# A change to a kernel

A Trainium2 kernel in raw Bass. Each change is traced through the code before it is run; then its result is given, and at the end why.

## The inputs

From the reference program:

~~~python
kernel_name = 'mk_flamingo_gated_d1_seqx_r4_17a505'
~~~

The reference program's inputs, by name, type and shape:

~~~text
x: float32 [8, 112, 256]
ctx_1024: float32 [8, 375, 256]
g_xattn: float32 [1]
g_ffn: float32 [1]
L0_ffn_gate_w: float32 [8, 256]
L0_ffn_gate_b: float32 [8]
L0_ffn_w1: float32 [8, 1024, 256]
L0_ffn_b1: float32 [8, 1024]
L0_ffn_w2: float32 [8, 256, 1024]
L0_ffn_b2: float32 [8, 256]
~~~

## The kernel

This version passes the check below. Parts that the changes do not touch are left out, as marked.

~~~python
from contextlib import ExitStack
import concourse.bass as bass
from concourse import mybir
P = 128
ALU = mybir.AluOpType
ACT = mybir.ActivationFunctionType
AX_X = mybir.AxisListType.X
F32 = mybir.dt.float32
BF16 = mybir.dt.bfloat16
F16 = mybir.dt.float16
I32 = mybir.dt.int32
U32 = mybir.dt.uint32
EPS = 1e-5
B, S, D = 8, 112, 256
CTX = 375
E, H = 8, 1024
TOKENS = B * S
KD, KH = D // P, H // P
CC, CR = 3, CTX // 3
SPARE = P - CR
CT = KD * CC * P
DL = D + 2 * E
CW = CT + CC * DL
ROW = D + 4
MEAN, VAR, RSTD, VEPS, X0 = 0, 1, 2, 3, 4
RAW = X0 + D
SL = S + E
CHUNKS = TOKENS // P
WARM = 10
AHEAD = 4
EARLY = 3
# ... lines 32 to 38 stand in the diff
NOWHERE = 65536.0
def gated_cross_attention_moe(nc, x, x_rest, ctx, small, w1t, w2t, b2, out):
    x2_dram = nc.dram_tensor("x2_rows", (TOKENS, ROW), F32, kind="Internal").ap()
    with ExitStack() as stack:
        def sb(name, shape, dt=F32):
            return stack.enter_context(nc.sbuf_tensor(name, shape, dt))
        def ps(name, shape):
            return stack.enter_context(nc.psum_tensor(name, shape, F32))
        def sem(name):
            return stack.enter_context(nc.semaphore(name))
        w1 = sb("w1", [P, E, KD * H])
        w2 = sb("w2", [P, E, KH * D])
        b2b = sb("b2b", [P, E * D])
        smalls = sb("smalls", [P, SMALL])
        gw, gb = smalls[:, 0:KD * E], smalls[:, KD * E:(KD + 1) * E]
        b1, gates = smalls[:, (KD + 1) * E:SMALL - 2], smalls[:, SMALL - 2:SMALL]
        tg = sb("tg", [P, 2])
        region = sb("region", [P, B * CW])
        cxs = region[:, :].rearrange("p (b n) -> p b n", b=B)
        cxT, cx = cxs[:, :, 0:CT], cxs[:, :, CT:CW]
        hid = region[:, 0:2 * H].rearrange("p (q n) -> p q n", q=2)
        hidT = region[:, 2 * H:4 * H].rearrange("p (q k n) -> p q k n", q=2, k=KH)
# ... lines 61 to 74 stand in the diff
        stats = sb("stats", [P, 6])
        stats2 = sb("stats2", [P, 6])
        mv = sb("mv", [P, B, 5])
# ... lines 78 to 80 left out
        ident = sb("ident", [P, P])
        tri = sb("tri", [P, S], BF16)
        ones = sb("ones", [P, P], BF16)
        iota_r = sb("iota_r", [P, P], BF16)
# ... lines 85 to 91 left out
        idw = sb("idw", [P, B])
        upto = sb("upto", [P, C, C])
        lg = sb("lg", [P, B, E])
        cand = sb("cand", [P, B, E])
        mx = sb("mx", [P, B])
        first = sb("first", [P, B])
# ... lines 98 to 104 stand in the diff
        base = sb("base", [P, B], I32)
        key = sb("key", [P, B])
        pick_r = sb("pick_r", [P, B, P], BF16)
# ... lines 108 to 110 left out
        from_row0 = sb("from_row0", [P, C], U32)
        to_row0 = sb("to_row0", [P, C], U32)
        empty0 = sb("empty0", [P, C])
# ... lines 114 to 117 left out
        flags = sb("flags", [P, C, MAX_OVER])
# ... lines 119 to 121 left out
        before = sb("before", [P, MAX_OVER, C])
        before_n = sb("before_n", [P, MAX_OVER, C])
        ej = sb("ej", [P, MAX_OVER])
        sj = sb("sj", [P, MAX_OVER])
        cj = sb("cj", [P, MAX_OVER])
# ... lines 127 to 144 stand in the diff
        cx_in = [sem(f"cx_in{b}") for b in range(B)]
        w1_in = [sem(f"w1_in{e}") for e in range(E)]
        w2_in = [sem(f"w2_in{e}") for e in range(E)]
        pool_step = sem("pool_step")
        ident_ok, gmean_ok, consts_ok = sem("ident_ok"), sem("gmean_ok"), sem("consts_ok")
        still_ok, gw_sum_ok = sem("still_ok"), sem("gw_sum_ok")
        tg_ok, veps_ok = sem("tg_ok"), sem("veps_ok")
        s1_ok, stats_ok, rstd_ok, xn_ok = sem("s1_ok"), sem("stats_ok"), sem("rstd_ok"), sem("xn_ok")
        xnT_done, xnT_ok = sem("xnT_done"), sem("xnT_ok")
        sc_done, gel_ok = sem("sc_done"), sem("gel_ok")
# ... lines 155 to 167 stand in the diff
        tok0_done, rows0_ok, to_rows0_ok = sem("tok0_done"), sem("rows0_ok"), sem("to_rows0_ok")
        picks_ok, tok_done, tok_read = sem("picks_ok"), sem("tok_done"), sem("tok_read")
        rows_ok, ctrl_ok = sem("rows_ok"), sem("ctrl_ok")
        cnt_read = sem("cnt_read")
        first_in = [sem("first_in0"), sem("first_in1")]
# ... lines 173 to 175 left out
        xgn_ok, xgT_done, xgT_ok = sem("xgn_ok"), sem("xgT_done"), sem("xgT_ok")
        h_done = sem("h_done")
        h0_ok, h1_ok = sem("h0_ok"), sem("h1_ok")
        hT_done = sem("hT_done")
        hTa_ok, hTd_ok = sem("hTa_ok"), sem("hTd_ok")
        y_done, base_ok, o_ok = sem("y_done"), sem("base_ok"), sem("o_ok")
# ... lines 182 to 184 left out
        def _(sp):
# ... lines 186 to 191 left out
            def load_expert(e):
                sp.dma_start(w1[:, e, :], w1t[e]).then_inc(w1_in[e], 16)
                sp.dma_start(w2[:, e, :], w2t[e]).then_inc(w2_in[e], 16)
# ... lines 195 to 202 left out
            sp.dma_start(x2[:, HEAD:B, :], x_rest).then_inc(x_in[3], 16)
# ... lines 204 to 207 left out
                load_context(b)
            load_expert(0)
# ... lines 210 to 222 stand in the diff
            pool.wait_ge(pool_step, 1)
            pool.affine_select(out=ident[:], in_=ident[:], compare_op=ALU.not_equal, fill=1.0, base=0,
                               pattern=[[-1, P]], channel_multiplier=1).then_inc(ident_ok, 1)
            pool.memset(g_mean[:], 1.0 / D).then_inc(gmean_ok, 1)
            pool.memset(power[:], -0.5).then_inc(pool_step, 1)
            pool.memset(eps[:], EPS).then_inc(pool_step, 1)
            pool.wait_ge(pool_step, 3)
# ... lines 230 to 235 left out
            def of_x(b):
                pool.wait_ge(stats_ok, b + 1)
                inverse_std(mv[0:S, b, :]).then_inc(rstd_ok, 1)
            def std_of_x(b):
                pool.wait_ge(rstd_ok, b + 1)
                pool.tensor_tensor(mv[0:S, b, 4:5], mv[0:S, b, 3:4], mv[0:S, b, 2:3], ALU.mult).then_inc(std_ok, 1)
            def of_x2(b):
                pool.wait_ge(stats2_ok, b + 1)
                inverse_std(x2[0:S, b, MEAN:X0]).then_inc(rstd2_ok, 1)
            def pick(b, group):
# ... lines 246 to 258 stand in the diff
            for b in range(2):
# ... lines 260 to 265 stand in the diff
                               pattern=[[1, S]], channel_multiplier=-1).then_inc(consts_ok, 1)
            pool.iota(iota_r[:], [[1, P]], base=0, channel_multiplier=0,
                      allow_small_or_imprecise_dtypes=True).then_inc(consts_ok, 1)
            pool.iota(iota_e[:], [[-1, E]], base=E, channel_multiplier=0,
                      allow_small_or_imprecise_dtypes=True).then_inc(consts_ok, 1)
            pool.iota(iota_c[:], [[-1, C]], base=C, channel_multiplier=0,
                      allow_small_or_imprecise_dtypes=True).then_inc(pool_step, 1)
# ... lines 273 to 280 left out
            pool.iota(idw[:], [[S, B]], base=1, channel_multiplier=1,
                      allow_small_or_imprecise_dtypes=True).then_inc(consts_ok, 1)
            pool.iota(row_1[:], [[0, 1]], base=1, channel_multiplier=1,
                      allow_small_or_imprecise_dtypes=True).then_inc(consts_ok, 1)
            pool.memset(upto[:], 1.0).then_inc(pool_step, 1)
            pool.wait_ge(pool_step, 7)
            pool.memset(iota_c0[:, 0:1], float(E)).then_inc(consts_ok, 1)
            pool.memset(iota_c0[:, 1:2], -1.0).then_inc(consts_ok, 1)
# ... lines 289 to 295 stand in the diff
                of_x2(b)
                if b < 2:
                    of_x(b + 6)
                    std_of_x(b + 6)
# ... lines 300 to 319 stand in the diff
                    bounds_check=TOKENS - 1, oob_is_err=False)
            def scatter(rows, idx):
                return pool.indirect_dma_start(
                    out=out, out_offset=bass.IndirectOffsetOnAxis(ap=idx, axis=0), in_=rows, in_offset=None,
# ... lines 324 to 330 stand in the diff
                gather(xg[:, j, :], from_row0[:, j:j + 1]).then_inc(landed, 16)
            pool.wait_ge(rows_ok, 1)
            pool.wait_ge(ctrl_ok, 1)
            n_over = pool.value_load(ctrl[0:1, 2 * MAX_OVER:2 * MAX_OVER + 1], min_val=0, max_val=MAX_OVER)
# ... lines 335 to 363 left out
        def _(act):
# ... lines 365 to 388 left out
            def gate_share(b):
                scored = sc_ps[b % 2][0:CR, 0:CC * SL].rearrange("p (c n) -> p c n", c=CC)
                act.wait_ge(cx_in[b], 16)
                act.activation(cx[0:CR, b, :].rearrange("p (c n) -> p c n", c=CC)[:, :, D:D + E], scored[:, :, S:SL],
                               ACT.Copy).then_inc(cg_ok, 1)
            def x_share(b):
                act.wait_ge(at_done, b + 1)
                act.wait_ge(std_ok, b + 1)
                act.activation(x2[0:S, b, RAW:ROW + E], at_ps[b % 2][0:S, D + E:DL], ACT.Copy,
                               scale=mv[0:S, b, 4:5]).then_inc(xl_ok, 1)
# ... lines 399 to 415 stand in the diff
            xnT_copy(0)
            xnT_copy(1)
# ... lines 418 to 420 left out
            for b in range(B):
                if b + 1 < B:
                    spare_rows(b + 1)
                if b + 2 < B:
                    xnT_copy(b + 2)
# ... lines 426 to 439 stand in the diff
                for k in pairs:
                    act.wait_ge(hT_done, 4 * j + k + 1)
# ... lines 442 to 450 stand in the diff
                    j = 2 * t + q
                    relu(j, q, j - 1)
                    xgT_copy(j + 1, 1 - q)
            relu(E, 0, E - 1)
            def h0_copy(m, q):
                act.wait_ge(h_done, 2 * m + 1)
                act.activation(hid[:, q, 0:H // 2], h_ps[0][:], ACT.Copy).then_inc(h0_ok, 1)
# ... lines 458 to 475 left out
        def _(dve):
# ... lines 477 to 483 left out
            def norm_x(b):
                dve.wait_ge(rstd_ok, b + 1)
                dve.tensor_scalar(xn[0:S, b, :], x2[0:S, b, X0:RAW], mv[0:S, b, 0:1], mv[0:S, b, 2:3],
                                  ALU.subtract, ALU.mult).then_inc(xn_ok, 1)
            def centre_gates(q):
                dve.wait_ge(gm_done, 1)
                dve.tensor_tensor(xnT[:, q, :].rearrange("p (k n) -> p k n", k=KD)[:, :, S:SL],
# ... lines 491 to 510 stand in the diff
                    dve.wait_ge(stats2_ok, b)
                dve.bn_stats(stats2[0:S, :], x2[0:S, b, X0:RAW]).then_inc(s2_ok, 1)
            def join_x2(b):
                dve.wait_ge(s2_ok, b + 1)
                dve.bn_aggr(x2[0:S, b, MEAN:MEAN + 2], stats2[0:S, :]).then_inc(stats2_ok, 1)
            def residual(b):
                add_attention(b)
                stats_x2(b)
# ... lines 519 to 530 stand in the diff
            def largest(b, n, group):
                dve.wait_ge(lg_ok, b + n)
                dve.tensor_reduce(mx[0:S, b:b + n], lg[0:S, b:b + n], AX_X, ALU.max).then_inc(mx_ok, 1)
            def candidates(b, n, group):
                dve.wait_ge(mx_ok, group)
                for c in range(b, b + n):
                    dve.scalar_tensor_tensor(out=cand[0:S, c, :], in0=lg[0:S, c, :], scalar=mx[0:S, c:c + 1],
                                             in1=iota_e[0:S, :], op0=ALU.is_equal, op1=ALU.mult).then_inc(cand_ok, 1)
            def first_one(b, n, group):
                dve.wait_ge(cand_ok, b + n)
                dve.tensor_reduce(first[0:S, b:b + n], cand[0:S, b:b + n], AX_X, ALU.max).then_inc(first_ok, 1)
            def one_hot(b, n, group):
                dve.wait_ge(first_ok, group)
                classes = iota_c0 if b < EARLY else iota_c
# ... lines 545 to 553 stand in the diff
                largest(b, n, group)
# ... lines 555 to 578 stand in the diff
            stats_x(0)
            dve.wait_ge(small_in, 16)
            dve.tensor_tensor(gw_sum[:], gw[:, 0:E], gw[:, E:KD * E], ALU.add).then_inc(gw_sum_ok, 1)
# ... lines 582 to 591 left out
            stats_x(5)
            norm_x(4)
# ... lines 594 to 636 stand in the diff
                instruction.then_inc(dve_step, 1)
                steps[0] += 1
# ... lines 639 to 648 stand in the diff
                step(dve.tensor_tensor(before[:], over_upto[:].unsqueeze(1).to_broadcast([P, MAX_OVER, C]),
                                       iota_j[:].unsqueeze(2).to_broadcast([P, MAX_OVER, C]), ALU.is_le))
                step(dve.tensor_reduce(ej[:], before[:], AX_X, ALU.add))
                step(dve.tensor_tensor(before_n[:], before[:], over[:].unsqueeze(1).to_broadcast([P, MAX_OVER, C]),
                                       ALU.mult))
# ... lines 654 to 687 left out
            def norm_block(j, q, rows, later=True):
                if later:
                    dve.wait_ge(xgT_done, j - 1)
                dve.tensor_scalar(xgn[:, q, :], rows[:, X0:ROW], rows[:, MEAN:MEAN + 1], rows[:, RSTD:RSTD + 1],
                                  ALU.subtract, ALU.mult).then_inc(xgn_ok, 1)
            def relu_pair(j, q, e, k):
                dve.wait_ge(hT_done, 4 * j + k + 1)
                for r in range(2):
                    dve.tensor_scalar(hidT[:, q, 2 * k + r, :], hT_ps[k][:, r * P:(r + 1) * P],
                                      b1[:, bass.ds(e * KH + 2 * k + r, 1)], 0.0, ALU.add,
                                      ALU.max).then_inc(hTd_ok, 1)
            def relu(j, q, e):
# ... lines 700 to 725 stand in the diff
            with dve.Fori(0, E // 2 - 2) as t:
                for r in range(2):
                    j = 2 * t + r + 1
                    relu(j + 1, r, j)
# ... lines 730 to 781 left out
        def _(pe):
            def turn_xn(b):
# ... lines 784 to 786 left out
                for k in range(KD):
                    mm = pe.transpose(xnT_ps[:, k * S:(k + 1) * S], xn[0:S, b, k * P:(k + 1) * P], ident[0:S, 0:S])
                mm.then_inc(xnT_done, 1)
            def scores(b):
# ... lines 791 to 794 left out
                for c in range(CC):
                    for k in range(KD):
                        mm = pe.matmul(sc_ps[b % 2][:, c * SL:(c + 1) * SL],
# ... lines 798 to 800 left out
            def attend(b):
# ... lines 802 to 805 left out
                for c in range(CC):
                    mm = pe.matmul(at_ps[b % 2][0:S, 0:DL], gel[:, b % 2, c * S:(c + 1) * S],
# ... lines 808 to 810 left out
            def same_batch(b, n, **flags):
                return pe.matmul(ranks(b)[0:S, b * C:(b + n) * C], tri[0:S, :], flat[:, b * C:(b + n) * C], **flags)
            def running(b, n, **flags):
                pe.wait_ge(cum_ok, b + n - 1)
                return pe.matmul(ranks(b)[0:S, b * C:(b + n) * C], ones[0:S, 0:S],
                                 cum[0:S].rearrange("p b e -> p (b e)")[:, b * C:(b + n) * C], **flags)
# ... lines 817 to 850 stand in the diff
                    if part % 2 == 1:
                        mm.then_inc(hT_done, 1)
            def down(j, q, e, parts=range(KH), y=y_ps):
                for part in parts:
                    pe.wait_ge((hTa_ok, hTd_ok)[part // 2 % 2], 4 * j + part // 4 * 2 + part % 2 + 1)
                    mm = pe.matmul(y[:, 0:D], hidT[:, q, part, :], w2[:, e, part * D:(part + 1) * D],
                                   start=(part == 0), stop=(part == KH - 1))
                if part == KH - 1:
                    mm.then_inc(y_done, 1)
# ... lines 860 to 873 left out
            keep_warm(2)
            pe.wait_ge(gwc_ok, 2)
# ... lines 876 to 933 stand in the diff
                down(j, j % 2, j - 1)
            def up_over(m, q, e, later=True):
                pe.wait_ge(xgT_ok, BLOCKS + m + 1)
                for n, read in enumerate((h0_ok, h1_ok)):
                    if later:
                        pe.wait_ge(read, m)
                    for k in range(KD):
                        mm = pe.matmul(h_ps[n][:], xgT[:, q, k * P:(k + 1) * P],
# ... lines 942 to 944 left out
            def turn_hidden(m, q):
# ... lines 946 to 949 left out
                for k in range(KH // 2):
                    for r in range(2):
                        mm = pe.transpose(hT_ps[k][:, r * P:(r + 1) * P],
# ... lines 953 to 1029 left out
~~~

## The check

Each version is built for the chip and then run in the instruction-level simulator with its race detector on. The run must end, and the outputs must be finite and agree with the reference within bounds. A version can fail by a data race, a semaphore race, a deadlock, NaN or inf, wrong values, a read of memory that it has not written, or a refusal by the build. The simulator fills memory that was never written with NaN and refuses most reads of bytes that still belong to an earlier tile.

## Change 1, to the kernel above

~~~diff
--- before.py
+++ after.py
@@ -32,7 +32,8 @@
 HEAD = 3
 C = E + 1
 BLOCKS = C
-MAX_OVER = CHUNKS - 1
+MAX_OVER = CHUNKS
+SMALL_BLOCK = 64
 SLOTS = MAX_OVER * C
 SMALL = KD * E + E + E * KH + 2
 LEAST = -3.4e38
@@ -61,14 +62,16 @@
         xg = region[:, 4 * H:4 * H + (BLOCKS + 2) * ROW].rearrange("p (j n) -> p j n", j=BLOCKS + 2)
         xgn = region[:, 7 * H:7 * H + 2 * D].rearrange("p (q n) -> p q n", q=2)
         xgT = region[:, 7 * H + 2 * D:7 * H + 4 * D].rearrange("p (q n) -> p q n", q=2)
-        xn2 = w2[:, E - 1, 0:EARLY * D].rearrange("p (b n) -> p b n", b=EARLY)
         gel = w1[:, E - 1, 0:2 * CC * S].rearrange("p (q n) -> p q n", q=2)
-        pick_x = w1[:, E - 1, H:H + EARLY * P].rearrange("p (b n) -> p b n", b=EARLY)
+        yT = w1[:, E - 1, 2 * CC * S:2 * CC * S + KD * SMALL_BLOCK]
+        pick_s = w1[:, E - 1, H:H + EARLY * SMALL_BLOCK].rearrange("p (b n) -> p b n", b=EARLY)
+        pick_x = w1[:, E - 1, H + EARLY * SMALL_BLOCK:H + EARLY * SMALL_BLOCK + (B - EARLY) * P]
+        pick_x = pick_x.rearrange("p (b n) -> p b n", b=B - EARLY)
         xn = w1[:, E - 2, 0:B * D].rearrange("p (b n) -> p b n", b=B)
+        xn2 = xn
         x2 = sb("x2", [P, B, ROW + E])
         xnT = w2[:, E - 1, H:H + 2 * KD * SL].rearrange("p (q n) -> p q n", q=2)
-        g_mean = sb("g_mean", [P, P])
-        still = sb("still", [P, P])
+        g_mean, still = w2[:, E - 1, 0:P], w2[:, E - 1, P:2 * P]
         gw_sum = sb("gw_sum", [P, E])
         pick_r0 = sb("pick_r0", [P, B, P], F16)
         pick_e0 = sb("pick_e0", [P, B, C], F16)
@@ -98,7 +101,10 @@
         oh = sb("oh", [P, B, C], BF16)
         rk = sb("rk", [P, B, C])
         rank = sb("rank", [P, B])
-        is_e0 = sb("is_e0", [P, EARLY])
+        is_e0 = sb("is_e0", [P, B])
+        far = sb("far", [P, EARLY])
+        cnt = sb("cnt", [P, C])
+        cnt_add = sb("cnt_add", [P, C])
         cum = sb("cum", [P, B, C], BF16)
         rank_i = sb("rank_i", [P, B], I32)
         rmod = sb("rmod", [P, B])
@@ -127,18 +133,22 @@
         ctrl = sb("ctrl", [P, 2 * MAX_OVER + 1], I32)
         banks = [ps(f"bank{i}", [P, 512]) for i in range(8)]
         xnT_ps, rk_ps = banks[0], banks[7]
-        xg0_ps = [banks[2], banks[0]]
+        xs_ps = banks[2]
+        x1_ps = [banks[4], banks[7]]
+        hTs_ps = [banks[5], banks[2], banks[3], banks[0]]
         at_ps = banks[3:5]
         gm_ps = banks[7]
         sc_ps = [banks[1], banks[5]]
-        tok0_ps, tok_ps = banks[0], banks[1]
+        tok_ps = banks[1]
+        tok0_ps = tok_ps[:, 256:256 + C]
         cnt_ps = tok_ps[:, 2 * SLOTS:2 * SLOTS + C]
         h_ps = banks[0:2]
         hT_ps = banks[2:6]
         y_ps, xgT_ps = banks[6], banks[7]
+        yT_ps, ys_ps = banks[6], banks[0]
         y_over_ps = banks[7]
         def ranks(b):
-            return {3: banks[6], 6: banks[1], B - 1: banks[6]}.get(b, rk_ps)
+            return {EARLY: banks[6], 6: banks[1]}.get(b, rk_ps)
         x_in = [sem("x_in0"), sem("x_in1"), sem("x_in2"), sem("x_in3")]
         small_in, b2_in = sem("small_in"), [sem("b2_in0"), sem("b2_in1")]
         cxT_in = [sem("cxT_in0"), sem("cxT_in1"), sem("cxT_in2")]
@@ -155,13 +165,15 @@
         at_done, x2_ok = sem("at_done"), sem("x2_ok")
         s2_ok, stats2_ok, rstd2_ok, xn2_ok = sem("s2_ok"), sem("stats2_ok"), sem("rstd2_ok"), sem("xn2_ok")
         gm_done, gwc_ok = sem("gm_done"), sem("gwc_ok")
-        cg_ok, xl_ok, spare_ok, last_l_ok = sem("cg_ok"), sem("xl_ok"), sem("spare_ok"), sem("last_l_ok")
+        cg_ok, xl_ok, spare_ok = sem("cg_ok"), sem("xl_ok"), sem("spare_ok")
         x2_stored = sem("x2_stored")
         dve_step = sem("dve_step")
         lg_ok, mx_ok, cand_ok = sem("lg_ok"), sem("mx_ok"), sem("cand_ok")
         first_ok, oh_ok, is_e0_ok, empty0_ok = sem("first_ok"), sem("oh_ok"), sem("is_e0_ok"), sem("empty0_ok")
         rk_done, rank_read, rank_ok = sem("rk_done"), sem("rank_read"), sem("rank_ok")
-        pick_x_ok, picks0_ok, placed = sem("pick_x_ok"), sem("picks0_ok"), sem("placed")
+        pick_s_ok, picks0_ok, placed = sem("pick_s_ok"), sem("picks0_ok"), sem("placed")
+        pick_mid_ok, pick_end_ok, yT_done, yT_ok = sem("pick_mid_ok"), sem("pick_end_ok"), sem("yT_done"), sem("yT_ok")
+        rank0_ok, far_ok, cnt_ok = sem("rank0_ok"), sem("far_ok"), sem("cnt_ok")
         pick_last_ok, place_last_ok, cnt_done = sem("pick_last_ok"), sem("place_last_ok"), sem("cnt_done")
         cum_ok = sem("cum_ok")
         std_ok, half_done, half_ok = sem("std_ok"), sem("half_done"), sem("half_ok")
@@ -210,13 +222,14 @@
             sp.dma_start(b2b[:, 0:D], b2[0:D].partition_broadcast(P)).then_inc(b2_in[0], 16)
             load_expert(1)
             sp.wait_ge(xnT_done, B)
-            sp.wait_ge(xgT_done, 1)
-            sp.wait_ge(first_in[1], 16)
+            sp.wait_ge(xgT_done, 2)
             sp.wait_ge(xg_in[0], 16)
             load_expert(2)
             sp.dma_start(b2b[:, D:E * D], b2[D:E * D].partition_broadcast(P)).then_inc(b2_in[1], 16)
-            for e in range(3, E):
+            for e in range(3, E - 1):
                 load_expert(e)
+            sp.wait_ge(y_done, 1)
+            load_expert(E - 1)
         @block.gpsimd
         def _(pool):
             pool.memset(ident[:], 0.0).then_inc(pool_step, 1)
@@ -246,13 +259,18 @@
                 pool.wait_ge(rank_ok, group)
                 pool.tensor_scalar(pick_r0[0:S, b, :], iota_r[0:S, :], rank[0:S, b:b + 1], None,
                                    ALU.is_equal).then_inc(picks0_ok, 1)
+            def pick_expert_0(b):
+                pool.wait_ge(rank_ok, 2)
+                pool.wait_ge(is_e0_ok, 3)
+                pool.tensor_scalar(pick_x[0:S, b - EARLY, :], iota_r[0:S, :], rank[0:S, b:b + 1], is_e0[0:S, b:b + 1],
+                                   ALU.is_equal, ALU.mult).then_inc(pick_mid_ok, 1)
             def place():
-                n = B - 1
-                pool.wait_ge(oh_ok, 5)
+                n = B - 2
+                pool.wait_ge(oh_ok, 3)
                 pool.tensor_tensor(pick_e0[0:S, 0:n, :], oh[0:S, 0:n, :],
                                    idw[0:S, 0:n].unsqueeze(2).to_broadcast([S, n, C]), ALU.mult).then_inc(placed, 1)
             def running_count(b):
-                pool.wait_ge(oh_ok, max(1, b - 2))
+                pool.wait_ge(oh_ok, 1 if b <= EARLY else 2 if b == EARLY + 1 else 3)
                 if b >= 2:
                     pool.wait_ge(cum_ok, b - 1)
                 pool.tensor_tensor(cum[0:S, b, :], cum[0:S, b - 1, :], oh[0:S, b - 1, :], ALU.add).then_inc(cum_ok, 1)
@@ -260,6 +278,8 @@
                 of_x(b)
             for b in range(2):
                 std_of_x(b)
+            of_x(2)
+            std_of_x(2)
             pool.memset(ones[:], 1.0).then_inc(pool_step, 1)
             pool.wait_ge(pool_step, 4)
             pool.affine_select(out=tri[:], in_=ones[:, 0:S], compare_op=ALU.is_gt, fill=0.0, base=0,
@@ -289,7 +309,10 @@
             pool.affine_select(out=upto[:], in_=upto[:], compare_op=ALU.is_ge, fill=0.0, base=0,
                                pattern=[[1, C], [-1, C]], channel_multiplier=0).then_inc(consts_ok, 1)
             pool.memset(cum[:, 0, :], 0.0).then_inc(consts_ok, 1)
-            for b in range(2, 6):
+            pool.memset(cnt_add[:], 0.0).then_inc(pool_step, 1)
+            pool.wait_ge(pool_step, 8)
+            pool.memset(cnt_add[:, 0:1], float(P - SMALL_BLOCK)).then_inc(consts_ok, 1)
+            for b in range(3, 6):
                 of_x(b)
                 std_of_x(b)
             for b in range(4):
@@ -300,20 +323,20 @@
             for b in range(1, EARLY + 1):
                 running_count(b)
             of_x2(4)
+            pick(0, 1)
+            pick(1, 1)
             running_count(4)
-            pick(0, 1)
+            pick(2, 1)
             of_x2(5)
-            pick(1, 1)
-            pick(2, 1)
             running_count(5)
             running_count(6)
+            place()
             of_x2(6)
             of_x2(7)
-            pick(3, 2)
-            pick(4, 2)
-            running_count(7)
-            place()
-            pick(5, 3)
+            for b in range(EARLY, 6):
+                pick_expert_0(b)
+            for b in range(EARLY, 6):
+                pick(b, 2)
             def gather(to, idx):
                 return pool.indirect_dma_start(
                     out=to, out_offset=None, in_=x2_dram, in_offset=bass.IndirectOffsetOnAxis(ap=idx, axis=0),
@@ -324,7 +347,7 @@
                     bounds_check=TOKENS - 1, oob_is_err=False)
             pool.wait_ge(x2_stored, 16 * B)
             pool.wait_ge(rows0_ok, 1)
-            for j in (1, 2, 0, *range(3, BLOCKS)):
+            for j in (2, 0, 1, *range(3, BLOCKS)):
                 if j >= 4:
                     pool.wait_ge(xg_in[j % 2], 16 * (j // 2 - 1))
                 landed = first_in[j] if j < 2 else xg_in[j % 2]
@@ -399,17 +422,29 @@
             def store_x2(b):
                 act.wait_ge(rstd2_ok, b + 1)
                 act.dma_start(x2_dram[b * S:(b + 1) * S, :], x2[0:S, b, 0:ROW]).then_inc(x2_stored, 16)
-            def expert_0():
+            def pick_early():
                 act.wait_ge(is_e0_ok, 1)
                 for b in range(EARLY):
                     act.wait_ge(picks0_ok, b + 1)
-                    act.activation(pick_x[0:S, b, :], pick_r0[0:S, b, :], ACT.Copy,
-                                   scale=is_e0[0:S, b:b + 1]).then_inc(pick_x_ok, 1)
+                    act.activation(pick_s[0:S, b, :], pick_r0[0:S, b, 0:SMALL_BLOCK], ACT.Copy,
+                                   scale=is_e0[0:S, b:b + 1]).then_inc(pick_s_ok, 1)
+            def small_copy():
+                act.wait_ge(xgT_done, 1)
+                act.activation(xgT[:, 0, 0:KD * SMALL_BLOCK], xs_ps[:, 0:KD * SMALL_BLOCK], ACT.Copy).then_inc(xgT_ok, 1)
+            def small_relu(k):
+                act.wait_ge(hT_done, k + 1)
+                for part in (2 * k, 2 * k + 1):
+                    act.activation(hidT[:, 0, part, 0:SMALL_BLOCK],
+                                   hTs_ps[k][:, part % 2 * SMALL_BLOCK:(part % 2 + 1) * SMALL_BLOCK], ACT.Relu,
+                                   bias=b1[:, part:part + 1]).then_inc((hTa_ok, hTd_ok)[k % 2], 1)
+            def yT_copy():
+                act.wait_ge(yT_done, 1)
+                act.activation(yT, yT_ps[:, 0:KD * SMALL_BLOCK], ACT.Copy).then_inc(yT_ok, 1)
             def first_halves():
                 act.wait_ge(half_done, 1)
-                act.activation(xgT[:, 0, 0:P], xg0_ps[0][:, 0:P], ACT.Copy).then_inc(half_ok, 1)
-                act.wait_ge(xgT_done, 1)
-                act.activation(xgT[:, 0, P:2 * P], xg0_ps[1][:, 0:P], ACT.Copy).then_inc(xgT_ok, 1)
+                act.activation(xgT[:, 1, 0:P], x1_ps[0][:, 0:P], ACT.Copy).then_inc(half_ok, 1)
+                act.wait_ge(xgT_done, 2)
+                act.activation(xgT[:, 1, P:2 * P], x1_ps[1][:, 0:P], ACT.Copy).then_inc(xgT_ok, 1)
             def xgT_copy(j, q, turned=xgT_ps):
                 act.wait_ge(xgT_done, j + 1)
                 act.activation(xgT[:, q, :], turned[:, 0:D], ACT.Copy).then_inc(xgT_ok, 1)
@@ -426,14 +461,19 @@
                 if b + 1 < B:
                     gelu(b + 1)
                     gate_share(b + 1)
-                    x_share(b)
                 if b == B - 2:
-                    expert_0()
+                    pick_early()
+                x_share(b)
                 if b >= 1:
                     store_x2(b - 1)
-                if b == B - 1:
-                    first_halves()
+            small_copy()
+            small_relu(0)
+            small_relu(1)
             store_x2(B - 1)
+            small_relu(2)
+            small_relu(3)
+            yT_copy()
+            first_halves()
             def relu(j, q, e, later=True, pairs=(0, 2)):
                 if later:
                     act.wait_ge(y_done, j - 1)
@@ -442,9 +482,7 @@
                     for r in range(2):
                         act.activation(hidT[:, q, 2 * k + r, :], hT_ps[k][:, r * P:(r + 1) * P], ACT.Relu,
                                        bias=b1[:, bass.ds(e * KH + 2 * k + r, 1)]).then_inc((hTa_ok, hTd_ok)[k % 2], 1)
-            relu(0, 0, 0, later=False, pairs=range(4))
-            xgT_copy(1, 1)
-            relu(1, 1, 0, later=False)
+            relu(1, 1, 0, later=False, pairs=range(4))
             xgT_copy(2, 0)
             with act.Fori(1, E // 2) as t:
                 for q in range(2):
@@ -491,20 +529,10 @@
                                   gw.rearrange("p (k e) -> p k e", k=KD),
                                   gm_ps[:, 0:E].unsqueeze(1).to_broadcast([P, KD, E]), ALU.subtract).then_inc(gwc_ok, 1)
             def add_attention(b):
-                n = D + E if b < B - 1 else D
                 dve.wait_ge(at_done, b + 1)
-                if b < B - 1:
-                    dve.wait_ge(xl_ok, b + 1)
-                dve.scalar_tensor_tensor(out=x2[0:S, b, X0:X0 + n], in0=at_ps[b % 2][0:S, 0:n], scalar=tg[0:S, 0:1],
-                                         in1=x2[0:S, b, X0:X0 + n], op0=ALU.mult, op1=ALU.add).then_inc(x2_ok, 1)
-            def add_last_logits():
-                b = B - 1
-                dve.wait_ge(std_ok, B)
-                dve.tensor_scalar(x2[0:S, b, RAW:ROW + E], at_ps[b % 2][0:S, D + E:DL], mv[0:S, b, 4:5], None,
-                                  ALU.mult).then_inc(xl_ok, 1)
-                dve.wait_ge(xl_ok, B)
-                dve.scalar_tensor_tensor(out=x2[0:S, b, RAW:ROW + E], in0=at_ps[b % 2][0:S, D:D + E], scalar=tg[0:S, 0:1],
-                                         in1=x2[0:S, b, RAW:ROW + E], op0=ALU.mult, op1=ALU.add).then_inc(last_l_ok, 1)
+                dve.wait_ge(xl_ok, b + 1)
+                dve.scalar_tensor_tensor(out=x2[0:S, b, X0:ROW + E], in0=at_ps[b % 2][0:S, 0:D + E], scalar=tg[0:S, 0:1],
+                                         in1=x2[0:S, b, X0:ROW + E], op0=ALU.mult, op1=ALU.add).then_inc(x2_ok, 1)
             def stats_x2(b):
                 dve.wait_ge(x2_ok, b + 1)
                 if b >= 1:
@@ -519,12 +547,11 @@
                 join_x2(b)
             def norm_x2(b):
                 dve.wait_ge(rstd2_ok, b + 1)
+                dve.wait_ge(xnT_done, b + 1)
                 dve.tensor_scalar(xn2[0:S, b, :], x2[0:S, b, X0:RAW], x2[0:S, b, MEAN:MEAN + 1],
                                   x2[0:S, b, RSTD:RSTD + 1], ALU.subtract, ALU.mult).then_inc(xn2_ok, 1)
             def logits(b, n):
                 dve.wait_ge(rstd2_ok, b + n)
-                if b + n == B:
-                    dve.wait_ge(last_l_ok, 1)
                 for c in range(b, b + n):
                     dve.scalar_tensor_tensor(out=lg[0:S, c, :], in0=x2[0:S, c, RAW:ROW + E], scalar=x2[0:S, c, RSTD:RSTD + 1],
                                              in1=gb[0:S, :], op0=ALU.mult, op1=ALU.add).then_inc(lg_ok, 1)
@@ -545,9 +572,9 @@
                 dve.tensor_tensor(oh[0:S, b:b + n], classes[0:S, :].unsqueeze(1).to_broadcast([S, n, C]),
                                   first[0:S, b:b + n].unsqueeze(2).to_broadcast([S, n, C]),
                                   ALU.is_equal).then_inc(oh_ok, 1)
-            def is_expert_0():
-                dve.wait_ge(first_ok, 1)
-                dve.tensor_scalar(is_e0[0:S, :], first[0:S, 0:EARLY], float(E), None,
+            def is_expert_0(b, n, group):
+                dve.wait_ge(first_ok, group)
+                dve.tensor_scalar(is_e0[0:S, b:b + n], first[0:S, b:b + n], float(E), None,
                                   ALU.is_equal).then_inc(is_e0_ok, 1)
             def route(b, n, group):
                 logits(b, n)
@@ -555,24 +582,33 @@
                 candidates(b, n, group)
                 first_one(b, n, group)
                 one_hot(b, n, group)
+                is_expert_0(b, n, group)
             def own_count(b, n, group):
                 dve.wait_ge(rk_done, group)
                 dve.tensor_tensor(rk[0:S, b:b + n], ranks(b)[0:S, b * C:(b + n) * C].rearrange("p (b e) -> p b e", b=n),
                                   oh[0:S, b:b + n], ALU.mult).then_inc(rank_read, 1)
-            def rank_of(b, n, group):
+            def rank_of(b, n, group, signal):
                 dve.wait_ge(rank_read, group)
-                dve.tensor_reduce(rank[0:S, b:b + n], rk[0:S, b:b + n], AX_X, ALU.add).then_inc(rank_ok, 1)
-            def rank_one(b, group):
-                dve.wait_ge(rk_done, group)
-                dve.wait_ge(rank_ok, group - 1)
-                dve.tensor_tensor_reduce(out=rk[0:S, b, :], in0=ranks(b)[0:S, b * C:(b + 1) * C], in1=oh[0:S, b, :],
-                                         scale=1.0, scalar=0.0, op0=ALU.mult, op1=ALU.add,
-                                         accum_out=rank[0:S, b:b + 1]).then_inc(rank_ok, 1)
-            def place(b):
-                dve.wait_ge(oh_ok, 6)
-                dve.tensor_scalar(pick_e0[0:S, b, :], oh[0:S, b, :], idw[0:S, b:b + 1], None, ALU.mult).then_inc(place_last_ok, 1)
-            def pick(b, group):
-                dve.wait_ge(rank_ok, group)
+                return dve.tensor_reduce(rank[0:S, b:b + n], rk[0:S, b:b + n], AX_X, ALU.add).then_inc(signal, 1)
+            def move_far():
+                dve.wait_ge(rank0_ok, 1)
+                dve.wait_ge(is_e0_ok, 1)
+                dve.scalar_tensor_tensor(out=far[0:S, :], in0=rank[0:S, 0:EARLY], scalar=float(SMALL_BLOCK),
+                                         in1=is_e0[0:S, 0:EARLY], op0=ALU.is_ge, op1=ALU.mult).then_inc(far_ok, 1)
+                dve.wait_ge(far_ok, 1)
+                dve.scalar_tensor_tensor(out=rank[0:S, 0:EARLY], in0=far[0:S, :], scalar=float(P - SMALL_BLOCK),
+                                         in1=rank[0:S, 0:EARLY], op0=ALU.mult, op1=ALU.add).then_inc(rank_ok, 1)
+            def pick_expert_0(b):
+                dve.wait_ge(rank_ok, 3)
+                dve.wait_ge(is_e0_ok, 4)
+                dve.tensor_scalar(pick_x[0:S, b - EARLY, :], iota_r[0:S, :], rank[0:S, b:b + 1], is_e0[0:S, b:b + 1],
+                                  ALU.is_equal, ALU.mult).then_inc(pick_end_ok, 1)
+            def place(b, n):
+                dve.wait_ge(oh_ok, 4)
+                dve.tensor_tensor(pick_e0[0:S, b:b + n, :], oh[0:S, b:b + n, :],
+                                  idw[0:S, b:b + n].unsqueeze(2).to_broadcast([S, n, C]),
+                                  ALU.mult).then_inc(place_last_ok, 1)
+            def pick(b):
                 dve.tensor_scalar(pick_r0[0:S, b, :], iota_r[0:S, :], rank[0:S, b:b + 1], None,
                                   ALU.is_equal).then_inc(pick_last_ok, 1)
             dve.memset(still[:], 0.0).then_inc(still_ok, 1)
@@ -594,43 +630,42 @@
             dve.wait_ge(tg_ok, 1)
             for b in range(B):
                 if b == 6:
-                    route(5, 1, 4)
+                    route(4, 2, 3)
                 add_attention(b)
                 stats_x2(b)
                 join_x2(b)
-                if 1 <= b <= EARLY:
+                if 1 <= b <= 5:
                     norm_x2(b - 1)
                 if b < 2:
                     stats_x(b + 6)
                 if b < 3:
                     norm_x(b + 5)
-                if b == 3:
-                    dve.wait_ge(consts_ok, 12)
+                if b == 2:
+                    dve.wait_ge(consts_ok, 13)
                     route(0, 3, 1)
-                    is_expert_0()
                 if b == 4:
+                    own_count(0, 3, 1)
+                    rank_of(0, 3, 1, rank0_ok)
+                    move_far()
                     route(3, 1, 2)
-                    own_count(0, 3, 1)
-                    rank_of(0, 3, 1)
-                if b == 5:
-                    route(4, 1, 3)
-                if b == 6:
-                    own_count(3, 2, 2)
-                    rank_of(3, 2, 2)
-            add_last_logits()
-            route(6, 1, 5)
-            rank_one(5, 3)
-            route(7, 1, 6)
-            place(7)
-            rank_one(6, 4)
-            rank_one(7, 5)
-            pick(7, 5)
-            pick(6, 4)
+            norm_x2(5)
+            own_count(3, 3, 2)
+            rank_of(3, 3, 2, rank_ok)
+            norm_x2(6)
+            route(6, 2, 4)
+            norm_x2(7)
+            own_count(6, 2, 3)
+            rank_of(6, 2, 3, rank_ok)
+            for b in (6, 7):
+                pick_expert_0(b)
+            for b in (6, 7):
+                pick(b)
+            place(6, 2)
             dve.wait_ge(tok0_done, 1)
-            dve.tensor_scalar(from_row0[:], tok0_ps[:, 0:C], -1.0, 0.0, ALU.add, ALU.max).then_inc(rows0_ok, 1)
-            dve.tensor_scalar(empty0[:], tok0_ps[:, 0:C], 0.0, NOWHERE, ALU.is_equal, ALU.mult).then_inc(empty0_ok, 1)
+            dve.tensor_scalar(from_row0[:], tok0_ps, -1.0, 0.0, ALU.add, ALU.max).then_inc(rows0_ok, 1)
+            dve.tensor_scalar(empty0[:], tok0_ps, 0.0, NOWHERE, ALU.is_equal, ALU.mult).then_inc(empty0_ok, 1)
             dve.wait_ge(empty0_ok, 1)
-            dve.scalar_tensor_tensor(out=to_row0[:], in0=tok0_ps[:, 0:C], scalar=-1.0, in1=empty0[:], op0=ALU.add,
+            dve.scalar_tensor_tensor(out=to_row0[:], in0=tok0_ps, scalar=-1.0, in1=empty0[:], op0=ALU.add,
                                      op1=ALU.add).then_inc(to_rows0_ok, 1)
             steps = [0]
             def step(instruction):
@@ -639,10 +674,12 @@
                 dve.wait_ge(dve_step, steps[0])
             def over_control():
                 dve.wait_ge(cnt_done, 1)
+                dve.tensor_tensor(cnt[:], cnt_ps, cnt_add[:], ALU.add).then_inc(cnt_read, 1)
+                dve.wait_ge(cnt_read, 1)
                 for c in range(MAX_OVER):
-                    last = dve.tensor_scalar(flags[:, :, c], cnt_ps, float(P * (c + 1)), None, ALU.is_gt)
-                last.then_inc(cnt_read, 1)
-                dve.wait_ge(cnt_read, 1)
+                    last = dve.tensor_scalar(flags[:, :, c], cnt[:], float(P * (c + 1)), None, ALU.is_gt)
+                last.then_inc(cnt_ok, 1)
+                dve.wait_ge(cnt_ok, 1)
                 step(dve.tensor_reduce(over[:], flags[:], AX_X, ALU.add))
                 step(dve.tensor_tensor(cum2[:], upto[:], over[:].unsqueeze(1).to_broadcast([P, C, C]), ALU.mult))
                 step(dve.tensor_reduce(over_upto[:], cum2[:], AX_X, ALU.add))
@@ -700,26 +737,23 @@
                 dve.wait_ge(y_done, j - 1)
                 for k in (1, 3):
                     relu_pair(j, q, e, k)
-            def bias_2(e, rows):
-                dve.scalar_tensor_tensor(out=rows[:, X0:ROW], in0=b2b[:, bass.ds(e * D, D)], scalar=tg[:, 1:2],
+            def bias_2(e, rows, n=P):
+                dve.scalar_tensor_tensor(out=rows[:, X0:ROW], in0=b2b[0:n, bass.ds(e * D, D)], scalar=tg[0:n, 1:2],
                                          in1=rows[:, X0:ROW], op0=ALU.mult, op1=ALU.add).then_inc(base_ok, 1)
-            def finish(j, rows, y=y_ps):
+            def finish(j, rows, y=y_ps, n=P):
                 dve.wait_ge(base_ok, j + 1)
                 dve.wait_ge(y_done, j + 1)
-                dve.scalar_tensor_tensor(out=rows[:, X0:ROW], in0=y[:, 0:D], scalar=tg[:, 1:2], in1=rows[:, X0:ROW],
+                dve.scalar_tensor_tensor(out=rows[:, X0:ROW], in0=y[0:n, 0:D], scalar=tg[0:n, 1:2], in1=rows[:, X0:ROW],
                                          op0=ALU.mult, op1=ALU.add).then_inc(o_ok, 1)
             over_control()
-            dve.wait_ge(first_in[1], 16)
-            norm_block(1, 1, xg[:, 1, :], later=False)
             dve.wait_ge(xg_in[0], 16)
             norm_block(2, 0, xg[:, 2, :], later=False)
             over_picks()
-            for k in (1, 3):
-                relu_pair(1, 1, 0, k)
             dve.wait_ge(first_in[0], 16)
             dve.wait_ge(b2_in[0], 16)
-            bias_2(0, xg[:, 0, :])
-            finish(0, xg[:, 0, :])
+            bias_2(0, xg[0:SMALL_BLOCK, 0, :], SMALL_BLOCK)
+            finish(0, xg[0:SMALL_BLOCK, 0, :], ys_ps, SMALL_BLOCK)
+            dve.wait_ge(first_in[1], 16)
             dve.wait_ge(xg_in[1], 16)
             norm_block(3, 1, xg[:, 3, :])
             over_table()
@@ -817,34 +851,70 @@
             def rank_sums(b, n):
                 running(b, n, start=True, stop=False)
                 same_batch(b, n, start=False, stop=True).then_inc(rk_done, 1)
-            def first_half(k):
-                for b in range(EARLY):
-                    pe.wait_ge(pick_x_ok, b + 1)
-                    mm = pe.matmul(xg0_ps[k][:, 0:P], xn2[0:S, b, k * P:(k + 1) * P], pick_x[0:S, b, :],
-                                   start=(b == 0), stop=(b == EARLY - 1))
-                return mm
+            def gather_small():
+                for k in range(KD):
+                    for b in range(EARLY):
+                        pe.wait_ge(pick_s_ok, b + 1)
+                        pe.wait_ge(xn2_ok, b + 1)
+                        mm = pe.matmul(xs_ps[:, k * SMALL_BLOCK:(k + 1) * SMALL_BLOCK], xn2[0:S, b, k * P:(k + 1) * P],
+                                       pick_s[0:S, b, :], start=(b == 0), stop=(b == EARLY - 1))
+                mm.then_inc(xgT_done, 1)
+            def gather_first(b):
+                pe.wait_ge(xn2_ok, b + 1)
+                for k in range(KD):
+                    mm = pe.matmul(x1_ps[k][:, 0:P], xn2[0:S, b, k * P:(k + 1) * P], pick_x[0:S, b - EARLY, :],
+                                   start=(b == EARLY), stop=(b == B - 1))
+                    if b == B - 1:
+                        mm.then_inc((half_done, xgT_done)[k], 1)
+            def up_small():
+                pe.wait_ge(xgT_ok, 1)
+                pe.wait_ge(w1_in[0], 16)
+                for part in range(KH):
+                    if part == 4:
+                        pe.wait_ge(x2_ok, B - 1)
+                    for n in range(KD):
+                        mm = pe.matmul(hTs_ps[part // 2][:, part % 2 * SMALL_BLOCK:(part % 2 + 1) * SMALL_BLOCK],
+                                       w1[:, 0, n * H + part * P:n * H + (part + 1) * P],
+                                       xgT[:, 0, n * SMALL_BLOCK:(n + 1) * SMALL_BLOCK], start=(n == 0), stop=(n == KD - 1))
+                    if part % 2 == 1:
+                        mm.then_inc(hT_done, 1)
+            def down_small(k):
+                for part in range(KH):
+                    if k == 0:
+                        pe.wait_ge((hTa_ok, hTd_ok)[part // 2 % 2], part // 4 * 2 + part % 2 + 1)
+                    mm = pe.matmul(yT_ps[:, k * SMALL_BLOCK:(k + 1) * SMALL_BLOCK],
+                                   w2[:, 0, part * D + k * P:part * D + (k + 1) * P], hidT[:, 0, part, 0:SMALL_BLOCK],
+                                   start=(part == 0), stop=(part == KH - 1))
+                if k == KD - 1:
+                    mm.then_inc(yT_done, 1)
+            def turn_small():
+                pe.wait_ge(yT_ok, 1)
+                for k in range(KD):
+                    mm = pe.transpose(ys_ps[0:SMALL_BLOCK, k * P:(k + 1) * P],
+                                      yT[:, k * SMALL_BLOCK:(k + 1) * SMALL_BLOCK], ident[:])
+                mm.then_inc(y_done, 1)
             def tokens(b):
-                return pe.matmul(tok0_ps[:, 0:C], pick_r0[0:S, b, :], pick_e0[0:S, b, :],
-                                 start=(b == 0), stop=(b == 6))
+                return pe.matmul(tok0_ps, pick_r0[0:S, b, :], pick_e0[0:S, b, :],
+                                 start=(b == 0), stop=(b == B - 1))
             def turn_block(j, q):
-                pe.wait_ge(xgn_ok, j)
+                pe.wait_ge(xgn_ok, j - 1)
                 for k in range(KD):
                     mm = pe.transpose(xgT_ps[:, k * P:(k + 1) * P], xgn[:, q, k * P:(k + 1) * P], ident[:])
                 mm.then_inc(xgT_done, 1)
             def up(j, parts=range(KH)):
-                e = max(j - 1, 0)
-                if j:
+                e = j - 1
+                if j == 1:
+                    pe.wait_ge(half_ok, 1)
+                else:
                     pe.wait_ge(xgT_ok, j + 1)
-                else:
-                    pe.wait_ge(half_ok, 1)
                 pe.wait_ge(w1_in[e], 16)
                 for part in parts:
                     k = part // 2
-                    if part % 2 == 0 and j >= 1:
+                    if part % 2 == 0:
                         pe.wait_ge((hTa_ok, hTd_ok)[k % 2], 4 * (j - 1) + k // 2 * 2 + 2)
                     for n in range(KD):
-                        if j == 0 and n == 1:
-                            pe.wait_ge(xgT_ok, 1)
+                        if j == 1 and n == 1:
+                            pe.wait_ge(xgT_ok, 2)
                         mm = pe.matmul(hT_ps[k][:, part % 2 * P:(part % 2 + 1) * P],
                                        w1[:, e, n * H + part * P:n * H + (part + 1) * P],
                                        xgT[:, j % 2, n * P:(n + 1) * P], start=(n == 0), stop=(n == KD - 1))
@@ -876,58 +946,69 @@
             for b in range(B):
                 if b + 1 < B:
                     scores(b + 1)
-                if b == 5:
-                    pe.wait_ge(consts_ok, 12)
-                    rank_sums(0, 3)
                 if b + 2 < B:
                     turn_xn(b + 2)
                 attend(b)
-                if b == 6:
-                    pe.wait_ge(oh_ok, 3)
-                    rank_sums(3, 2)
-            first_half(0).then_inc(half_done, 1)
-            first_half(1).then_inc(xgT_done, 1)
+                if b == 4:
+                    pe.wait_ge(consts_ok, 13)
+                    pe.wait_ge(oh_ok, 1)
+                    rank_sums(0, 3)
+            gather_small()
+            pe.wait_ge(oh_ok, 3)
+            rank_sums(3, 3)
+            up_small()
+            pe.wait_ge(pick_mid_ok, 1)
+            pe.wait_ge(x2_ok, B)
+            gather_first(3)
+            pe.wait_ge(rank_read, 2)
+            pe.wait_ge(w2_in[0], 16)
+            down_small(0)
+            pe.wait_ge(cum_ok, 6)
             pe.wait_ge(oh_ok, 4)
-            pe.wait_ge(rank_read, 1)
-            rank_sums(5, 1)
-            up(0, (0, 1))
-            pe.wait_ge(oh_ok, 5)
-            rank_sums(6, 1)
-            up(0, (2, 3))
-            pe.wait_ge(rank_read, 2)
-            running(B - 1, 1, start=True, stop=False)
-            pe.wait_ge(oh_ok, 6)
-            same_batch(B - 1, 1, start=False, stop=True).then_inc(rk_done, 1)
-            up(0, (4,))
+            of_6, of_7 = ranks(6)[0:S, 6 * C:7 * C], ranks(6)[0:S, 7 * C:8 * C]
+            pe.matmul(of_6, ones[0:S, 0:S], cum[0:S, 6, :], start=True, stop=False)
+            pe.matmul(of_6, tri[0:S, :], oh[0:S, 6, :], start=False, stop=True)
+            pe.matmul(of_7, ones[0:S, 0:S], cum[0:S, 6, :], start=True, stop=False)
+            pe.matmul(of_7, ones[0:S, 0:S], oh[0:S, 6, :], start=False, stop=False)
+            pe.matmul(of_7, tri[0:S, :], oh[0:S, 7, :], start=False, stop=True).then_inc(rk_done, 1)
+            down_small(1)
+            pe.wait_ge(pick_mid_ok, 2)
+            gather_first(4)
+            pe.wait_ge(pick_mid_ok, 3)
+            gather_first(5)
+            pe.wait_ge(pick_end_ok, 1)
+            gather_first(6)
+            pe.wait_ge(pick_end_ok, 2)
+            gather_first(7)
+            pe.wait_ge(rank_read, 3)
+            pe.matmul(cnt_ps, ones[0:S, :], cum[0:S, 6, :], start=True, stop=False)
+            pe.matmul(cnt_ps, ones[0:S, :], oh[0:S, 6, :], start=False, stop=False)
+            pe.matmul(cnt_ps, ones[0:S, :], oh[0:S, 7, :], start=False, stop=True).then_inc(cnt_done, 1)
             pe.wait_ge(placed, 1)
             for b in range(6):
                 pe.wait_ge(picks0_ok, b + 1)
                 tokens(b)
             pe.wait_ge(place_last_ok, 1)
-            for b in (7, 6):
-                pe.wait_ge(pick_last_ok, 8 - b)
+            for b in (6, 7):
+                pe.wait_ge(pick_last_ok, b - 5)
                 mm = tokens(b)
             mm.then_inc(tok0_done, 1)
-            pe.matmul(cnt_ps, ones[0:S, :], cum[0:S, B - 1, :], start=True, stop=False)
-            pe.matmul(cnt_ps, ones[0:S, :], oh[0:S, B - 1, :], start=False, stop=True).then_inc(cnt_done, 1)
-            up(0, range(5, KH))
-            pe.wait_ge(w2_in[0], 16)
-            down(0, 0, 0, range(0, KH - 2))
-            turn_block(1, 1)
-            down(0, 0, 0, range(KH - 2, KH))
-            up(1, range(0, KH - 2))
+            up(1)
+            turn_small()
+            down(1, 1, 0, range(0, KH - 2))
             turn_block(2, 0)
-            up(1, range(KH - 2, KH))
+            down(1, 1, 0, range(KH - 2, KH))
             up(2, range(0, KH // 2))
             pe.wait_ge(picks_ok, 1)
             for b in range(B):
                 mm = pe.matmul(tok_ps[:, 0:2 * SLOTS], pick_r[0:S, b, :], pick_k[0:S, b, :],
                                start=(b == 0), stop=(b == B - 1))
             mm.then_inc(tok_done, 1)
-            up(2, range(KH // 2, KH))
-            for j in range(1, E - 1):
-                if j >= 2:
-                    up(j + 1)
+            up(2, range(KH // 2, KH - 2))
+            turn_block(3, 1)
+            up(2, range(KH - 2, KH))
+            for j in range(2, E - 1):
+                up(j + 1)
                 turn_block(j + 2, j % 2)
                 pe.wait_ge(w2_in[j - 1], 16)
                 pe.wait_ge(o_ok, j)
~~~

### Trace

1. Hunks in order.
- Constants: MAX_OVER 6→7 (CHUNKS = 7), SLOTS 54→63, SMALL_BLOCK = 64.
- Views: yT, pick_s and pick_x in `w1[:, E-1]`; xn2 becomes xn (`w1[:, E-2]`); g_mean and still go into `w2[:, E-1]`.
- New tiles: is_e0 widened, far, cnt, cnt_add. PSUM: xs, x1, hTs, tok0, yT, ys re-banked; ranks(7) now follows bank 1. Semaphores are added and last_l_ok removed.
- SP: waits of the weight loads; expert 7 after `y_done` 1.
- Pool: of_x(2) earlier, cnt_add, counts, picks, gather order.
- ACT: pick_early, small_copy, small_relu, yT_copy, first_halves.
- DVE: logits of batch 7 merged, grouping 3/1/2/2, move_far, over_control, finish on 64 rows.
- PE: a 64-row first block, then block 1 gathered by matmul.

2. Do the aliases overlap? A w1 slice has 2048 columns. gel is 0:672, yT 672:800, pick_s 1024:1216, pick_x 1216:1856. In w2[7], g_mean/still are 0:256 and xnT is 1024:1504. All are disjoint.

3. Can a weight load overwrite live views? `load_expert(6)` writes xn2 after `sp.wait_ge(xgT_done, 2)`, which the last gather_first(7) matmul raises, after every xn2 read. `load_expert(7)` follows `sp.wait_ge(y_done, 1)`, raised by turn_small after yT, pick_x and gel are read. The visible keep_warm use of still is before the batch loop. Closed.

4. Is xn overwritten by norm_x2 too soon? `dve.wait_ge(xnT_done, b + 1)` orders it after turn_xn(b). norm_x2 runs 0..7 in order, so `xn2_ok` b+1 names batch b.

5. Do the constants count? pool_step stands at 7 after upto; cnt_add's memset makes 8, and its column-0 write waits for 8. consts_ok gains one, 12→13, and both waits say 13. Does the early of_x(2) block? It needs stats_ok 3; the visible DVE work before the batch loop reaches stats_x(5) and needs no consts_ok. Lines 582 to 591 are left out, so stats_x(2) itself is not seen there.

6. Pool against DVE, first trips. At b=2 route(0,3) needs rstd2_ok 3. Pool reaches of_x2(2) after of_x(6), of_x(7), whose stats DVE issues at b=0 and b=1, and join_x2(2) precedes route. At b=4 own_count needs rk_done 1; PE, after attend(4), needs oh_ok 1 and cum_ok 2; Pool makes cum 1..3 after of_x2(3). No cycle. Middle: pick(0) waits rank_ok 1 from move_far; running_count(4) needs oh_ok 2, issued after move_far at the same b. route(4,2) at b=6 needs rstd2_ok 6, from of_x2(5), which follows pick(2). ACT's pick_early precedes x_share(6), which DVE b=6 needs; it waits only on picks 0..2. Closed.

7. Tail. rank_sums(3,3) needs cum_ok 5 and oh_ok 3. own_count(3) gives rank_read 2, rank_of gives rank_ok 2, then Pool's pick_expert_0 (is_e0_ok 3, reached at route(4,2)). PE's of_6/of_7 need cum_ok 6 and oh_ok 4; route(6,2) needs rstd2_ok 8, and Pool does of_x2(7) before any pick_mid. rk_done 3 feeds own_count(6), then rank_ok 3, pick_end_ok, place. Each wait precedes its dependent in one direction.

8. Are the rank sums right? cum[6] holds batches 0..5. of_6 = cum6 + tri·oh6; of_7 = cum6 + ones·oh6 + tri·oh7. Groups run one after another in bank 1 (columns 54:63, 63:72), so the second start clears only bits. The Trainium skill's PSUM page says data survives such a clear. cnt sums cum6, oh6 and oh7.

9. The 64-row block: expert-0 ranks 64 and up in batches 0..2 gain 64, so rank 64 becomes 128, outside iota_r 0..127 and in overflow chunk 1. cnt column 0 gains 64: 64 tokens give 128, not > 128; 65 give 129. The same boundary. Rows 64..127 have tok0 = 0, so from_row is 0 and to_row is 65535, beyond `bounds_check=TOKENS - 1`. finish touching 64 rows is consistent. The other classes keep their ranks. For the late batches class 1 is expert 0 and is_e0 compares first with 8, so pick_x masks the same class.

10. Banks, one at a time.
- Bank 5: up_small part 0 after xgT_ok 1; small_copy follows gelu(7) and gate_share(7) on ACT, whose queue is strict FIFO per the Trainium skill.
- Bank 2: xs is read by small_copy before hTs[1] is written (xgT_ok 1).
- Bank 3: `pe.wait_ge(x2_ok, B - 1)` covers batch 6; ACT's read is before it through xl_ok 7.
- Bank 4: gather_first waits x2_ok 8.
- Bank 7: own_count(0) is ordered through pick_mid_ok. x1's open groups in banks 4 and 7 have no other writer between: down_small is in bank 6, of_6/of_7 in bank 1.
- Bank 6: down_small waits rank_read 2; down(1) follows turn_small's yT_ok 1.
- Bank 1: cnt waits rank_read 3; tok0 starts after cnt closes, on other columns, and DVE reads neither until tok0_done. The later tok matmul waits picks_ok, after the cnt read.
- Bank 0: hTs[3] is read before ys, since down_small(0) waits hTd 4.

11. Block counters. hT_done: small 1..4, block 1 5..8. up(1) waits hTa/hTd 2 and 4, and writes bank 4 after half_ok. relu(1) on ACT brings both hTa and hTd to 8. Could DVE's first hTd mix with ACT's last? DVE relu(2) needs hT_done 10; PE issues up(2) after down(1) part 7, which waits hTd 8. All ACT increments are in first. Closed.

12. xgT: small 1, block 1 2, copy(2) 3. up(2) waits 3; turn_block(2) waits xgn_ok 1, turn_block(3) waits 2. turn_block(3) rewrites bank 7 after up(2)'s xgT_ok 3, so copy(2) is finished. ACT's relu(2) needs hT_done 9 and 11, both raised by parts 1 and 5, issued before turn_block(3); copy(3) then proceeds. The loop starts at j=2 with up(3) on xgT_ok 4 and `o_ok` 2. Skipping o_ok 1 before down(1) leaves y_ps safe, because block 0 ends in bank 0.

13. Gathers: j=2 lands on xg_in[0], then first_in[0] and first_in[1]; DVE waits each before use, first_in[1] before block 1's rows. SP waits xg_in[0] 16, reachable without any load it guards. The region's xg, hidT and xgT overlay cx; all are written after gather_small's xgT_done 1, hence after attend(7).

14. Operands: up_small's output is 128×64, turn_small's is 64×128. No Pool operand lies in PSUM; each DVE instruction has one PSUM input. The two pointer scalars of pick_expert_0 are both fp32. SBUF growth is a few small tiles plus SLOTS-sized ones against 1024 bytes per partition freed; the full total cannot be formed.

15. Nothing found leads to a failure. The riskiest new access is xn2 over xn in the slice that expert 6 overwrites, closed by `sp.wait_ge(xgT_done, 2)` with the xnT_done wait in norm_x2. The remaining doubt is left-out lines that scale with MAX_OVER. The forecast is a pass.

Verdict before the run: it passes the check (chance of passing: 80 in 100).

### Result

The version passed the check. It also gave the right result on a Trainium2 chip.

## Why change 1 passed

A near version failed with a data race:

~~~text
PsumBankConflict: PSUM bank conflict (core 0): Activation READ(bank5) and the earlier PE WRITE(bank5) both use PSUM bank 5, partitions 0-31, and nothing orders them: the earlier instruction is PE instruction #126 and engine Activation is only synchronized with PE instructions through #116.
Prior Instruction I-2214 :  PE Matmult out=[dt.float32@bank5_set+384:[[512, 128], [1, 64]]] in=[dt.float32@region_set+7744:[[12672, 128], [1, 64]], dt.float32@w1_set+1792:[[16384, 128], [1, 128]]] start_tensor_calc=False stop_tensor_calc=True tile_size=(128, 128) tile_position=(0, 0) 
[cut]
~~~

From that version to this one (the hunks that bear on the fault; 5 others are left out):

~~~diff
--- before.py
+++ after.py
@@ -135,10 +135,11 @@
         xnT_ps, rk_ps = banks[0], banks[7]
         xs_ps = banks[2]
-        x1_ps = [banks[0], banks[4]]
-        hTs_ps = banks[5]
+        x1_ps = [banks[4], banks[7]]
+        hTs_ps = [banks[5], banks[2], banks[3], banks[0]]
         at_ps = banks[3:5]
         gm_ps = banks[7]
         sc_ps = [banks[1], banks[5]]
-        tok0_ps, tok_ps = banks[7], banks[1]
+        tok_ps = banks[1]
+        tok0_ps = tok_ps[:, 256:256 + C]
         cnt_ps = tok_ps[:, 2 * SLOTS:2 * SLOTS + C]
         h_ps = banks[0:2]
@@ -434,6 +435,7 @@
                 act.wait_ge(hT_done, k + 1)
                 for part in (2 * k, 2 * k + 1):
-                    act.activation(hidT[:, 0, part, 0:SMALL_BLOCK], hTs_ps[:, part * SMALL_BLOCK:(part + 1) * SMALL_BLOCK],
-                                   ACT.Relu, bias=b1[:, part:part + 1]).then_inc((hTa_ok, hTd_ok)[k % 2], 1)
+                    act.activation(hidT[:, 0, part, 0:SMALL_BLOCK],
+                                   hTs_ps[k][:, part % 2 * SMALL_BLOCK:(part % 2 + 1) * SMALL_BLOCK], ACT.Relu,
+                                   bias=b1[:, part:part + 1]).then_inc((hTa_ok, hTd_ok)[k % 2], 1)
             def yT_copy():
                 act.wait_ge(yT_done, 1)
@@ -869,6 +871,8 @@
                 pe.wait_ge(w1_in[0], 16)
                 for part in range(KH):
+                    if part == 4:
+                        pe.wait_ge(x2_ok, B - 1)
                     for n in range(KD):
-                        mm = pe.matmul(hTs_ps[:, part * SMALL_BLOCK:(part + 1) * SMALL_BLOCK],
+                        mm = pe.matmul(hTs_ps[part // 2][:, part % 2 * SMALL_BLOCK:(part % 2 + 1) * SMALL_BLOCK],
                                        w1[:, 0, n * H + part * P:n * H + (part + 1) * P],
                                        xgT[:, 0, n * SMALL_BLOCK:(n + 1) * SMALL_BLOCK], start=(n == 0), stop=(n == KD - 1))
~~~

The riskiest place is the small first block. In `up_small`, PE raises `hT_done` after every second part and goes on writing, while `small_relu(k)` on ACT starts at `act.wait_ge(hT_done, k + 1)`. Nothing holds PE back for that read, so the pairs must sit in different banks. `hTs_ps = [banks[5], banks[2], banks[3], banks[0]]` does this: pair k has a bank of its own, no later part touches it, and each read follows its pair's completed write. The banks' earlier readers are covered too: `pe.wait_ge(x2_ok, B - 1)` before part 4 protects bank 3.

The near version had `hTs_ps = banks[5]` for all eight parts. The message names a PE write at bank 5 offset 384 with weights at 1792, which is part 6 (6·64), n = 1 (1024 + 6·128), against an ACT read of bank 5. The read is likely in `small_relu(0)`: from part 1's last matmul to part 6's is 10 matmuls, as from #116 to #126. Disjoint columns do not help. The rule, from the skill's PSUM page and the message, is that two engines need an order per bank and quadrant. The rest of that diff moves the other tenants of the banks.

The trace in hindsight. No step's conclusion proves false here, though two wordings slip: in step 1, batch 7's rank sums reach bank 1 through `ranks(6)`, while `ranks(7)` itself would return `rk_ps` in bank 7; in step 6, `pick_early` also waits for `is_e0_ok` 1, which route(0,3) raises earlier. Step 10 carries the verdict, but it reaches the real risk only in part: for bank 5 it tests `up_small part 0` against earlier readers, and for banks 2 and 3 likewise; for bank 0 it orders the read of hTs[3] before the later write of ys. It does not ask whether `up_small` itself still writes a bank while `small_relu` reads it. The list form of `hTs_ps` answers that. Step 15 names xn2 over xn as riskiest, a different place from the near version's fault. The pass settles, for the paths that this run took, the left-out lines of steps 5 and 15, and it settles the unformed SBUF total of step 14; the chip run gave the right result as well.

To carry over. When a change lets ACT read finished pieces of a PSUM result while PE still writes later pieces in the same quadrants, check that each piece has its own bank, or that PE waits for the read; disjoint columns of one bank do not suffice.
